# A change to a kernel

A Trainium2 kernel in raw Bass. Each change is traced through the code before it is run; then its result is given, and at the end why.

## The inputs

From the reference program:

~~~python
kernel_name = 'mk_gnn_resnorm_d2_gnn_r32_b1bfe8'
~~~

The reference program's inputs, by name, type and shape:

~~~text
x: float32 [3125, 16]
src: int32 [100000]
dst: int32 [100000]
edge_attr_16: float32 [100000, 16]
L0_gnn_W_msg: float32 [16, 256]
L0_gnn_b_msg: float32 [256]
L0_gnn_W_attn: float32 [16, 256]
L0_gnn_b_attn: float32 [256]
L1_gnn_eps1: float32 []
L1_gnn_w1a: float32 [16, 16]
L1_gnn_b1a: float32 [16]
L1_gnn_w1b: float32 [16, 16]
L1_gnn_b1b: float32 [16]
L1_gnn_eps2: float32 []
L1_gnn_w2a: float32 [16, 16]
L1_gnn_b2a: float32 [16]
L1_gnn_w2b: float32 [16, 16]
L1_gnn_b2b: float32 [16]
~~~

## The kernel

This version passes the check below. Parts that the changes do not touch are left out, as marked.

~~~python
from contextlib import ExitStack
import concourse.bass as bass
from concourse import mybir
F32 = mybir.dt.float32
BF16 = mybir.dt.bfloat16
FP16 = mybir.dt.float16
I32 = mybir.dt.int32
ALU = mybir.AluOpType
ACT = mybir.ActivationFunctionType
AX = mybir.AxisListType
P = 128
N = 3125
E = 100000
F = 16
C = F * F
NT = -(-N // P)
NP = NT * P
G = 8
GROUPS = (E + N * (G - 1)) // G
T = -(-GROUPS // (3 * P)) * 3
S = T * P
ROW = 102
KROWS = 100
SR = 256
SROWS = -(-E // SR)
STEPS = -(-(T + NT) // 3) * 3
WIN = 20
NW = NP // WIN
CW = WIN * NT
ET = -(-E // (2 * P)) * 2
BIG = 1.0e30
FAR = 3.0e38
FLAG = N
PREP = 8
PP = 125
PC = E // PP // PREP
EPS = 1e-5
BLOCKS = [(n0, min(512, NP - n0)) for n0 in range(0, NP, 512)]
NB = len(BLOCKS)
assert GROUPS <= S and PP * PC * PREP == E and NW % 2 == 0 and NW * WIN == NP
def ge(eng, sema, value):
    if not isinstance(value, int) or value > 0:
        eng.wait_ge(sema, value)
def program(nc, x, src, dst, ef, w_msg, b_msg, w_att, b_att, gin, out):
    with ExitStack() as ctx:
        def sem(name):
            return ctx.enter_context(nc.semaphore(name))
        def sb(name, shape, dt, at=ctx):
            return at.enter_context(nc.sbuf_tensor(name, shape, dt))
        def dram(name, shape, dt):
            return nc.dram_tensor(name, shape, dt).ap()
# ... lines 52 to 61 left out
        bank = [ctx.enter_context(nc.psum_tensor(f"bank{i}", [P, 512], F32)) for i in range(8)]
# ... lines 63 to 66 left out
        iota_key = sb("iota_key", [P, CW], FP16)
        iota_lo = sb("iota_lo", [P, P], FP16)
        ones_row = sb("ones_row", [1, P], F32)
        w500 = sb("w500", [P, NW], F32)
        wst = sb("wst", [KROWS, 2 * C], BF16)
        own_t = sb("own_t", [P, T], F32)
        est_i = sb("est_i", [P, T + 1], I32)
        empty = sb("empty", [P, T * G], I32)
        step_tile = sb("step_tile", [1, STEPS], I32)
        step_win = sb("step_win", [1, STEPS], I32)
        step_w128 = sb("step_w128", [P, STEPS], F32)
        win_pair = sb("win_pair", [1, NW + 1], I32)
        kb = sb("kb", [P, ET], F32)
        lo = sb("lo", [P, ET], BF16)
        setup = ExitStack()
        r_a = sb("r_a", [1, NP + 8], F32, setup)
        r_b = sb("r_b", [1, NP], F32, setup)
        r_c = sb("r_c", [1, NP], F32, setup)
        r_g = sb("r_g", [1, NP], F32, setup)
        r_i = sb("r_i", [1, NP], I32, setup)
        ef_in = sb("ef_in", [PP, 2, PC, F], F32, setup)
# ... lines 88 to 92 left out
        ones_t = sb("ones_t", [PP, N * F // PP], F32, setup)
        pad_end = sb("pad_end", [1, 8], F32, setup)
        pads_i = sb("pads_i", [1, SR], I32, setup)
        found_r = sb("found_r", [P, NT], F32, setup)
        found_i = sb("found_i", [P, NT], I32, setup)
        start_nm = sb("start_nm", [P, NT], F32, setup)
        start_t = sb("start_t", [NT, P], F32, setup)
        search = ExitStack()
        rl_i = sb("rl_i", [1, SROWS], I32, search)
        rl_f = sb("rl_f", [1, SROWS], F32, search)
        rl_b = sb("rl_b", [P, SROWS], F32, search)
        less = sb("less", [P, NT, SROWS], BF16, search)
        srow = sb("srow", [P, NT, SR], I32, search)
        search.close()
        tables = ExitStack()
        nm4 = sb("nm4", [NT, 4, P], F32, tables)
        slot_i = sb("slot_i", [P, NT], I32, tables)
        pay = sb("pay", [P, NT, 4], F32, tables)
        gt = sb("gt", [T, P, 4], F32, tables)
# ... lines 112 to 159 left out
        st1 = sb("st1", [P, NT], F32, level2)
        st2 = sb("st2", [P, NT], F32, level2)
        level2.close()
        levels.close()
        levelx = ExitStack()
        x_sb = sb("x_sb", [P, NT, F], F32, levelx)
        levelx.close()
        ginx = ExitStack()
        cnt = sb("cnt", [P, NT, NP], BF16, ginx)
        hot_lo = sb("hot_lo", [P, 2, P], BF16, ginx)
        hot_key = sb("hot_key", [P, 2, CW], BF16, ginx)
        zero_b = sb("zero_b", [P, CW], BF16, ginx)
        xs = sb("xs", [P, NT, 3, F], BF16, ginx)
        xr = sb("xr", [P, NT, F], F32, ginx)
        xt = sb("xt", [F, 512], F32, ginx)
        agg = sb("agg", [3 * F, 512], F32, ginx)
        ut = sb("ut", [F, 512], F32, ginx)
        gw = sb("gw", [3 * F, 2, F], F32, ginx)
        gwe = sb("gwe", [F, 2, F], F32, ginx)
        gb = sb("gb", [F, 2, F], F32, ginx)
# ... lines 180 to 182 left out
        ginx.close()
        (const_ready, pool_step, dve_step, in_x, in_last, in_src, pad_out, last_ready, last_bcast, rows_found, search_in,
         start_ready, start_turned, start_kept, start_out, row_in, row_ready, row_out, nm_in, nm_turned, scatter_ready,
         scattered, table_in, carry_ready, carry_turned, carry_scanned, carry_back, owner_ready, owner_out, owner_in,
         fence_ready, fence_out, owners_turned, tables_ready, w_in, w_split, w_out, wk_ready, wk_bcast, er_in, er_ready,
         er_turned, fill_ready, rows_high, rows_resid, rows_mid, rows_done, x_out, pre_fill, flag_done, tr_done, eft_done,
         mm_done, p1, p2, p3, exp_done, p5, sum_done, mtr_done, mev_done, sev_done, fence_in, scan_done, mc_done,
         mtb_done, sub_done, wexp_done, wmul_done, own_done, node_ps, node_add, ln_var, ln_sd, x1_ready, hot_ready,
         hot_used, win_ps, win_ev, gin_in, xs_ready, conv_ps, conv_ev, xt_ps, xt_ev, hid_ps, hid_ev, map2, lsm_e, lsm_s,
         lsm_l, y_ready, out_done, zero_ready, x_zero) = [sem(n) for n in (
             "const_ready pool_step dve_step in_x in_last in_src pad_out last_ready last_bcast rows_found search_in "
             "start_ready start_turned start_kept start_out row_in row_ready row_out nm_in nm_turned scatter_ready "
             "scattered table_in carry_ready carry_turned carry_scanned carry_back owner_ready owner_out owner_in "
             "fence_ready fence_out owners_turned tables_ready w_in w_split w_out wk_ready wk_bcast er_in er_ready "
             "er_turned fill_ready rows_high rows_resid rows_mid rows_done x_out pre_fill flag_done tr_done eft_done "
             "mm_done p1 p2 p3 exp_done p5 sum_done mtr_done mev_done sev_done fence_in scan_done mc_done "
             "mtb_done sub_done wexp_done wmul_done own_done node_ps node_add ln_var ln_sd x1_ready hot_ready "
             "hot_used win_ps win_ev gin_in xs_ready conv_ps conv_ev xt_ps xt_ev hid_ps hid_ev map2 lsm_e lsm_s "
             "lsm_l y_ready out_done zero_ready x_zero").split()]
        ef_ld = [sem(f"ef_ld{i}") for i in range(2)]
        rows_out = [sem(f"rows_out{i}") for i in range(2)]
        blk_in = [sem(f"blk_in{i}") for i in range(3)]
        h_in = [sem(f"h_in{i}") for i in range(3)]
        spill_out = [sem(f"spill_out{i}") for i in range(3)]
        md_in = [sem(f"md_in{i}") for i in range(3)]
        block = ctx.enter_context(nc.Block())
        @block.sync
        def _(sp):
            sp.wait_ge(const_ready, 4)
            with nc.allow_non_contiguous_dma(reason="the last destination of each search row"):
                sp.dma_start(rl_i[0:1, 0:SROWS - 1],
                             dst[0:(SROWS - 1) * SR].rearrange("(a r c) -> a r c", a=1, c=SR)[:, :, SR - 1]).then_inc(in_last, 16)
            last = E - (SROWS - 1) * SR
            sp.dma_start(dst_rows[0:SROWS - 1, :], dst[0:(SROWS - 1) * SR].rearrange("(r c) -> r c", c=SR)).then_inc(pad_out, 16)
            sp.dma_start(dst_rows[SROWS - 1:SROWS, 0:last], dst[(SROWS - 1) * SR:E].rearrange("(a c) -> a c", a=1)).then_inc(pad_out, 16)
            sp.dma_start(dst_rows[SROWS - 1:SROWS, last:SR], pads_i[0:1, 0:SR - last]).then_inc(pad_out, 16)
            sp.dma_start(x_table[0:N, :], x).then_inc(x_out, 16)
            sp.dma_start(x_table[FLAG:FLAG + N, :].rearrange("(p r) f -> p (r f)", p=PP), ones_t[:, :]).then_inc(x_out, 16)
            sp.dma_start(group_table.rearrange("(t p) k -> t (p k)", p=P), pads[0:T, 0:4 * P]).then_inc(x_out, 16)
            sp.dma_start(edge_rows[E:E + G, :].rearrange("(a e) r -> a (e r)", a=1),
                         pads[0:1, 0:G * ROW // 2].bitcast(BF16)).then_inc(x_out, 16)
            sp.wait_ge(start_kept, 1)
            sp.dma_start(start_row_d[0:NP].rearrange("(t p) -> t p", p=P), start_t[:, :]).then_inc(start_out, 16)
            sp.dma_start(start_row_d[NP:NP + 8].rearrange("(a p) -> a p", a=1), pad_end[0:1, :]).then_inc(start_out, 16)
            sp.wait_ge(start_out, 32)
            sp.dma_start(r_a[0:1, :], start_row_d.rearrange("(a p) -> a p", a=1)).then_inc(row_in, 16)
            sp.dma_start(r_b[0:1, :], start_row_d[1:NP + 1].rearrange("(a p) -> a p", a=1)).then_inc(row_in, 16)
            sp.wait_ge(row_ready, 1)
            sp.dma_start(g0_row_d.rearrange("(a p) -> a p", a=1), r_g[0:1, :]).then_inc(row_out, 16)
# ... lines 232 to 234 left out
            sp.dma_start(nm4[:, 1, :], slot_row_d.rearrange("(t p) -> t p", p=P)).then_inc(nm_in, 16)
            sp.dma_start(nm4[:, 2, :], start_row_d[1:NP + 1].rearrange("(t p) -> t p", p=P)).then_inc(nm_in, 16)
            sp.dma_start(nm4[:, 3, :], start_row_d[0:NP].rearrange("(t p) -> t p", p=P)).then_inc(nm_in, 16)
            sp.wait_ge(scattered, 16 * NT)
            sp.dma_start(gt[:, :, :], group_table.rearrange("(t p) k -> t p k", p=P)).then_inc(table_in, 16)
# ... lines 240 to 247 left out
            def spill(t, b):
                sp.wait_ge(sev_done, t + 1)
                sp.dma_start(group_sums[bass.ds(t, 1)].rearrange("a p c -> p (a c)"), spb[:, b, :]).then_inc(spill_out[b], 16)
            for t in range(3):
                spill(t, t)
# ... lines 253 to 260 left out
            def load(k, b):
                ge(sp, node_ps, k - 2)
                sp.nop(nofuse=True)
                tile = sp.value_load(step_tile[0:1, bass.ds(k, 1)], min_val=0, max_val=T - 1)
                sp.dma_start(md[:, b, :], group_sums[bass.ds(tile, 1)].rearrange("a p c -> p (a c)")).then_inc(md_in[b], 16)
# ... lines 266 to 289 left out
        def _(pool):
            done = [0]
            def link(ins):
                done[0] += 1
                ins.then_inc(pool_step, 1)
                pool.wait_ge(pool_step, done[0])
            def iota(t, pattern, channel=0):
                link(pool.iota(t, pattern, base=0, channel_multiplier=channel, allow_small_or_imprecise_dtypes=True))
# ... lines 298 to 333 left out
            for t in range(NT):
                pool.indirect_dma_start(group_table, bass.IndirectOffsetOnAxis(ap=slot_i[:, t:t + 1], axis=0),
                                        pay[:, t, :], None, bounds_check=S - 1, oob_is_err=False).then_inc(scattered, 16)
            pool.wait_ge(tables_ready, 1)
            base = done[0]
            def fetch(t, b):
                ge(pool, tr_done, t - 2)
                pool.nop(nofuse=True)
                pool.tensor_copy(estc[:, b:b + 1], est_i[:, bass.ds(t, 1)]).then_inc(pool_step, 1)
                pool.wait_ge(pool_step, base + 1 if isinstance(t, int) and t == 0 else base + 2 * t)
                pool.nop(nofuse=True)
                pool.indirect_dma_start(blk[:, b, :, :].rearrange("p g r -> p (g r)"), None, edge_rows,
                                        bass.IndirectOffsetOnAxis(ap=estc[:, b:b + 1], axis=0)).then_inc(blk_in[b], 16)
            def gather(t, b, i):
                pool.wait_ge(blk_in[b], 16 * (i + 1))
# ... lines 349 to 351 left out
                srcs = blk[:, b, :, :].rearrange("p g r -> p (g r)").bitcast(I32)\
                    .rearrange("p (g r) -> p g r", g=G)[:, :, KROWS // 2]
                pool.tensor_tensor(idxi[:, b, :], srcs, empty[:, bass.ds(t * G, G)], ALU.add).then_inc(pool_step, 1)
                pool.wait_ge(pool_step, base + 2 * t + 3)
                pool.nop(nofuse=True)
                for j in range(G):
                    pool.indirect_dma_start(hb[:, b, j, :], None, x_table,
                                            bass.IndirectOffsetOnAxis(ap=idxi[:, b, j:j + 1], axis=0)).then_inc(h_in[b], 16)
            fetch(0, 0)
            for t in range(3):
                fetch(t + 1, (t + 1) % 3)
                gather(t, t, 0)
            with pool.Fori(1, T // 3) as i:
                for b in range(3):
                    fetch(3 * i + b + 1, (b + 1) % 3)
                    gather(3 * i + b, b, i)
            pool.wait_ge(blk_in[0], 16 * (T // 3 + 1))
            pool.wait_ge(mc_done, STEPS)
            pool.memset(x_sb[:, :, :], 0.0).then_inc(x_zero, 1)
        @block.tensor
        def _(pe):
            pe.wait_ge(const_ready, 4)
            pe.wait_ge(last_ready, 1)
            pe.matmul(bank[0][:, 0:SROWS], ones_row[0:1, :], rl_f[0:1, :], start=True, stop=True).then_inc(last_bcast, 1)
            pe.wait_ge(start_ready, 1)
            pe.transpose(bank[1][0:NT, 0:P], start_nm[:, :], identf[:, :]).then_inc(start_turned, 1)
            pe.wait_ge(nm_in, 64)
            for k in range(4):
                mm = pe.transpose(bank[2][:, k * NT:(k + 1) * NT], nm4[:, k, :], identf[0:NT, 0:NT])
            mm.then_inc(nm_turned, 1)
            pe.wait_ge(wk_ready, 1)
            pe.matmul(bank[6][:, 0:STEPS], ones_row[0:1, :], kwin[0:1, :], start=True, stop=True).then_inc(wk_bcast, 1)
            pe.wait_ge(carry_ready, 1)
            pe.transpose(bank[3][0:4, 0:T], carry[:, :], identf[0:T, 0:T]).then_inc(carry_turned, 1)
# ... lines 386 to 399 left out
            def turn(t, b):
                pe.wait_ge(flag_done, t + 1)
                ge(pe, eft_done, t)
                for j in range(G):
                    mm = pe.transpose(turned[0:KROWS, j * P:(j + 1) * P], blk[:, b, j, 0:KROWS], identb[:, :])
                mm.then_inc(tr_done, 1)
            def message(t, b, j):
                if j == 0:
                    pe.wait_ge(eft_done, t + 1)
                ge(pe, p1, G * t + j - 3)
                pe.matmul(bank[j % 4][:, :], eft[:, b, j, :], wst[:, :], start=True, stop=True).then_inc(mm_done, 1)
            def total(t, b, j):
                if j == 0:
                    ge(pe, sev_done, t)
                if j % 4 == 0:
                    pe.wait_ge(p5, 2 * t + j // 4 + 1)
                mm = pe.matmul(bank[5][:, :], identf[:, :], em[:, b, j, :, :].rearrange("p a c -> p (a c)"),
                               start=(j == 0), stop=(j == G - 1))
                if j == G - 1:
                    mm.then_inc(sum_done, 1)
            def turn_max(t, b):
                pe.wait_ge(p2, 4 * t + 4)
                ge(pe, mev_done, t)
                for h in range(2):
                    mm = pe.transpose(bank[6][:, h * P:(h + 1) * P], spb[:, b, h * P:(h + 1) * P], identf[:, :])
                mm.then_inc(mtr_done, 1)
            def step(t, b, before=3, left=3):
                def totals(*slots):
                    for j in slots:
                        if before >= 2:
                            total(t - 2, (b + 1) % 3, j)
# ... lines 431 to 459 left out
            for t in (T - 2, T - 1):
                for j in range(G):
                    total(t, t % 3, j)
            def turn_back(k, b):
                pe.wait_ge(mc_done, k + 1)
                ge(pe, sub_done, k - 2)
                for h in range(2):
                    mm = pe.transpose(bank[b][:, h * P:(h + 1) * P], mc[:, b, h, :], identf[:, :])
                mm.then_inc(mtb_done, 1)
            def to_nodes(k, b):
                pe.wait_ge(wmul_done, k + 1)
                ge(pe, node_add, k - 2)
                pe.matmul(bank[3 + b][:, :], own_hot[:, b, :], md[:, b, C:3 * C], start=True, stop=True).then_inc(node_ps, 1)
            def join(k, b):
                turn_back(k, b)
                if not isinstance(k, int) or k > 0:
                    to_nodes(k - 1, (b + 2) % 3)
            for k in range(3):
                join(k, k)
            with pe.Fori(1, STEPS // 3) as i:
                for b in range(3):
                    join(3 * i + b, b)
            to_nodes(STEPS - 1, 2)
            pe.wait_ge(zero_ready, 1)
            def window(w, b):
                ge(pe, win_ev, w - 1)
                pe.nop(nofuse=True)
                first = pe.value_load(win_pair[0:1, bass.ds(w, 1)], min_val=0, max_val=ET // 2 - 1)
                last = pe.value_load(win_pair[0:1, bass.ds(w + 1, 1)], min_val=0, max_val=ET // 2 - 1)
                pe.matmul(bank[b][:, 0:CW], zero_b[:, 0:P], zero_b[:, :], start=True, stop=False)
                with pe.Fori(first, last + 1) as i:
                    for q in range(2):
                        pe.wait_ge(hot_ready, 2 * (i + w) + q + 1)
                        pe.matmul(bank[b][:, 0:CW], hot_lo[:, q, :], hot_key[:, q, :], start=False, stop=False).then_inc(hot_used, 1)
                pe.matmul(bank[b][:, 0:CW], zero_b[:, 0:P], zero_b[:, :], start=False, stop=True).then_inc(win_ps, 1)
            for w in range(2):
                window(w, w)
            with pe.Fori(1, NW // 2) as v:
                for b in range(2):
                    window(2 * v + b, b)
            pe.wait_ge(win_ev, NW)
            pe.wait_ge(gin_in, 16 * 16)
            for c in range(2):
                pe.wait_ge(xs_ready, c + 1)
                feat = (x1, hn)[c]
                for q, (n0, n) in enumerate(BLOCKS):
                    k = c * NB + q
                    ge(pe, xt_ev, k)
                    for t in range(n0 // P, (n0 + n) // P):
# ... lines 509 to 518 left out
                    pe.matmul(bank[6][0:F, 0:n], gw[:, c, :], agg[:, 0:n], start=True, stop=False)
                    pe.matmul(bank[6][0:F, 0:n], gwe[:, c, :], xt[:, 0:n], start=False, stop=True).then_inc(hid_ps, 1)
                    pe.wait_ge(hid_ev, k + 1)
                    for t in range(n0 // P, (n0 + n) // P):
# ... lines 523 to 526 left out
        def _(act):
            ef_v = ef.rearrange("(p c e) f -> p c (e f)", p=PP, c=PREP)
            rows_v = edge_rows[0:E, :].rearrange("(p c e) r -> p c (e r)", p=PP, c=PREP)
            act.dma_start(src_i[:, :, :], src.rearrange("(p c e) -> p c e", p=PP, c=PREP)).then_inc(in_src, 16)
            for c in range(2):
                act.dma_start(ef_in[:, c, :, :].rearrange("p e f -> p (e f)"), ef_v[:, c]).then_inc(ef_ld[c], 16)
            act.wait_ge(pre_fill, 2)
            for c in range(PREP):
# ... lines 535 to 537 left out
                act.activation(rows[:, b, :, 0:3 * F].rearrange("p e (k f) -> p e k f", k=3),
                               ef_in[:, b, :, :].unsqueeze(2).to_broadcast([PP, PC, 3, F]), ACT.Copy).then_inc(rows_high, 1)
                act.wait_ge(rows_resid, c + 1)
                act.activation(rows[:, b, :, 3 * F:5 * F].rearrange("p e (k f) -> p e k f", k=2),
                               resid[:, :, :].unsqueeze(2).to_broadcast([PP, PC, 2, F]), ACT.Copy).then_inc(rows_mid, 1)
                if c + 2 < PREP:
                    act.wait_ge(rows_high, c + 1)
# ... lines 545 to 565 left out
            def flags(t, b, i):
                act.wait_ge(blk_in[b], 16 * (i + 1))
                act.nop(nofuse=True)
                act.activation(blk[:, b, :, KROWS - 1], empty[:, bass.ds(t * G, G)], ACT.Copy).then_inc(flag_done, 1)
            def keep_turned(t, b):
                act.wait_ge(tr_done, t + 1)
                ge(act, mm_done, G * (t - 2))
                act.activation(eft[:, b, :, :].rearrange("p g e -> p (g e)"), turned[0:KROWS, :], ACT.Copy).then_inc(eft_done, 1)
            def exps(t, b):
                for q in range(2):
                    act.wait_ge(p3, 2 * t + q + 1)
                    act.activation(em[:, b, 4 * q:4 * q + 4, 0, :], em[:, b, 4 * q:4 * q + 4, 0, :], ACT.Exp).then_inc(exp_done, 1)
            def keep_max(t, b):
                act.wait_ge(mtr_done, t + 1)
                act.nop(nofuse=True)
                act.activation(mt[:, :, bass.ds(t * P, P)], bank[6][:, 0:2 * P].rearrange("p (h g) -> p h g", h=2),
                               ACT.Copy).then_inc(mev_done, 1)
            def keep_sums(t, b, i):
                act.wait_ge(sum_done, t + 1)
                ge(act, spill_out[b], 16 * i)
                act.activation(spb[:, b, C:3 * C], bank[5][:, :], ACT.Copy).then_inc(sev_done, 1)
            def step(t, b, i, before=3, left=3):
                if left >= 2:
                    keep_turned(t + 2, (b + 2) % 3)
                if before >= 1:
                    keep_max(t - 1, (b + 2) % 3)
                if before >= 2:
                    keep_sums(t - 2, (b + 1) % 3, i - 1 if b < 2 else i)
                exps(t, b)
                if left >= 3:
                    flags(t + 3, b, i + 1)
# ... lines 597 to 611 left out
            def maxima(k, b):
                ge(act, mtb_done, k - 2)
                act.nop(nofuse=True)
                tile = act.value_load(step_tile[0:1, bass.ds(k, 1)], min_val=0, max_val=T - 1)
                act.nop(nofuse=True)
                act.activation(mc[:, b, :, :], mt[:, :, bass.ds(tile * P, P)], ACT.Copy).then_inc(mc_done, 1)
            def factors(k, b):
                act.wait_ge(sub_done, k + 1)
                act.activation(md[:, b, 0:C], md[:, b, 0:C], ACT.Exp).then_inc(wexp_done, 1)
# ... lines 621 to 625 left out
            with act.Fori(1, STEPS // 3 - 1) as i:
                for b in range(3):
                    maxima(3 * i + b + 2, (b + 2) % 3)
                    factors(3 * i + b, b)
            maxima(STEPS - 1, 2)
            for b in range(3):
                factors(STEPS - 3 + b, b)
            act.wait_ge(ln_var, 1)
            act.activation(st2[:, :], st1[:, :], ACT.Sqrt).then_inc(ln_sd, 1)
            with act.Fori(0, NW // 2) as v:
                for b in range(2):
                    act.wait_ge(win_ps, 2 * v + b + 1)
                    act.nop(nofuse=True)
                    act.activation(cnt[:, :, bass.ds((2 * v + b) * WIN, WIN)],
                                   bank[b][:, 0:CW].rearrange("p (n h) -> p h n", h=NT), ACT.Copy).then_inc(win_ev, 1)
            for c in range(2):
                for q, (n0, n) in enumerate(BLOCKS):
                    k = c * NB + q
                    act.wait_ge(xt_ps, k + 1)
                    ge(act, hid_ps, k)
                    act.activation(xt[:, 0:n], bank[4][0:F, 0:n], ACT.Copy).then_inc(xt_ev, 1)
                    act.wait_ge(conv_ps, k + 1)
                    act.activation(agg[:, 0:n], bank[5][0:3 * F, 0:n], ACT.Copy).then_inc(conv_ev, 1)
                    act.wait_ge(hid_ps, k + 1)
                    ge(act, map2, k)
                    act.activation(ut[:, 0:n], bank[6][0:F, 0:n], ACT.Relu, bias=gba[:, c:c + 1]).then_inc(hid_ev, 1)
            act.wait_ge(lsm_e, 1)
            act.activation(hn[:, :, :], hn2[:, :, :], ACT.Exp).then_inc(lsm_s, 1)
            act.wait_ge(lsm_e, 2)
            act.activation(st2[:, :], st1[:, :], ACT.Ln).then_inc(lsm_l, 1)
            act.wait_ge(ln_var, 2)
            act.activation(st2[:, :], st1[:, :], ACT.Sqrt).then_inc(ln_sd, 1)
        @block.vector
        def _(dve):
            done = [0]
            def link(ins):
                done[0] += 1
                ins.then_inc(dve_step, 1)
                dve.wait_ge(dve_step, done[0])
            dve.wait_ge(const_ready, 4)
            dve.wait_ge(in_last, 16)
            dve.tensor_copy(rl_f[:, :], rl_i[:, :]).then_inc(last_ready, 1)
            dve.wait_ge(last_bcast, 1)
            link(dve.tensor_copy(rl_b[:, :], bank[0][:, 0:SROWS]))
            link(dve.tensor_tensor(less[:, :, :], rl_b[:, :].unsqueeze(1).to_broadcast([P, NT, SROWS]),
                                   node_id[:, :].unsqueeze(2).to_broadcast([P, NT, SROWS]), ALU.is_lt))
            link(dve.tensor_reduce(found_r[:, :], less[:, :, :], AX.X, ALU.add))
            dve.tensor_copy(found_i[:, :], found_r[:, :]).then_inc(rows_found, 1)
            dve.wait_ge(in_src, 16)
            def split_rows(c):
                b = c % 2
                dve.wait_ge(rows_high, c + 1)
                ge(dve, rows_mid, c)
                ge(dve, rows_done, 2 * c)
                dve.tensor_tensor(resid[:, :, :], ef_in[:, b, :, :], rows[:, b, :, 0:F], ALU.subtract).then_inc(rows_resid, 1)
                dve.tensor_copy(rows[:, b, :, :].rearrange("p e r -> p (e r)").bitcast(I32)
                                .rearrange("p (e r) -> p e r", e=PC)[:, :, KROWS // 2], src_i[:, c, :]).then_inc(rows_done, 1)
                dve.wait_ge(rows_mid, c + 1)
                dve.tensor_tensor(rows[:, b, :, 5 * F:6 * F], resid[:, :, :], rows[:, b, :, 3 * F:4 * F],
                                  ALU.subtract).then_inc(rows_done, 1)
            for c in range(3):
                split_rows(c)
# ... lines 688 to 691 left out
            dve.scalar_tensor_tensor(out=start_nm[:, :], in0=found_r[:, :], scalar=float(SR), in1=start_nm[:, :],
                                     op0=ALU.mult, op1=ALU.add).then_inc(start_ready, 1)
            dve.wait_ge(start_turned, 1)
            dve.tensor_copy(start_t[:, :], bank[1][0:NT, 0:P]).then_inc(start_kept, 1)
            for c in range(3, 6):
                split_rows(c)
            dve.wait_ge(row_in, 32)
            link(dve.tensor_tensor(r_c[:, :], r_b[:, :], r_a[:, 0:NP], ALU.subtract))
            link(dve.tensor_scalar(r_i[:, :], r_c[:, :], float(G - 1), None, ALU.add))
            link(dve.tensor_scalar(r_i[:, :], r_i[:, :], 3, None, ALU.arith_shift_right))
            link(dve.tensor_copy(r_b[:, :], r_i[:, :]))
            link(dve.tensor_scalar(r_c[:, :], r_c[:, :], 0.0, float(2 * S), ALU.is_equal, ALU.mult))
            link(dve.tensor_tensor_scan(r_g[:, :], r_b[:, :], r_b[:, :], 0.0, ALU.add, ALU.max))
            link(dve.tensor_copy(r_i[0:1, 0:NT], r_g[0:1, P - 1:NP:P]))
            link(dve.tensor_scalar(r_i[0:1, 0:NT], r_i[0:1, 0:NT], 7, None, ALU.arith_shift_right))
            link(dve.tensor_copy(win_pair[:, :], r_a[0:1, 0:NP + 1:WIN]))
            link(dve.tensor_scalar(win_pair[:, :], win_pair[:, :], 8, None, ALU.arith_shift_right))
            link(dve.tensor_tensor(r_g[:, :], r_g[:, :], r_b[:, :], ALU.subtract))
            dve.tensor_tensor(r_c[:, :], r_c[:, :], r_g[:, :], ALU.add).then_inc(row_ready, 1)
            for c in range(6, PREP):
                split_rows(c)
            dve.wait_ge(fill_ready, 3)
            link(dve.tensor_copy(kt_f[:, :], r_i[0:1, 0:NT]))
            link(dve.tensor_tensor(kt_f[:, :], kt_f[:, :], kst[:, 0:NT], ALU.add))
            link(dve.tensor_tensor(kcmp[:, :, :], kt_f[:, :].unsqueeze(1).to_broadcast([1, STEPS, NT]),
                                   kst[:, :].unsqueeze(2).to_broadcast([1, STEPS, NT]), ALU.is_lt))
# ... lines 718 to 720 left out
            link(dve.tensor_scalar(step_tile[:, :], kst[:, :], float(T - 1), None, ALU.min))
            dve.tensor_scalar(kwin[:, :], kwin[:, :], float(P), None, ALU.mult).then_inc(wk_ready, 1)
            dve.wait_ge(nm_turned, 1)
            nmv = bank[2][:, 0:4 * NT].rearrange("p (k t) -> p k t", k=4)
# ... lines 725 to 732 left out
            link(dve.tensor_copy(wh[:, 1, :], wf[:, :]))
            dve.tensor_tensor(wh[:, 2, :], wf[:, :], wh[:, 1, :], ALU.subtract).then_inc(w_split, 1)
            dve.wait_ge(er_in, 96)
            link(dve.tensor_scalar(eh[:, :, :], er[:, 0, :, :], 7, None, ALU.arith_shift_right))
# ... lines 737 to 746 left out
            link(dve.tensor_copy(carry_r[:, 1:T + 1], bank[3][0:4, 0:T]))
            dve.tensor_tensor_scan(carry_r[:, :], carry_r[:, :], carry_r[:, :], 0.0, ALU.max, ALU.max).then_inc(carry_scanned, 1)
            dve.wait_ge(carry_back, 1)
            link(dve.tensor_copy(carry_b[:, :], bank[4][0:T, 0:4]))
            for k in range(3):
                link(dve.tensor_scalar(gs[:, k, :], gs[:, k, :], carry_b[:, k:k + 1], None, ALU.max))
            dve.tensor_scalar(gs[:, 3, :], gs[:, 3, :], carry_b[:, 3:4], None, ALU.max).then_inc(owner_ready, 1)
            dve.wait_ge(owner_in, 16)
            link(dve.tensor_tensor(own_p[:, :], own_p[:, :], gs[:, 0, :], ALU.not_equal))
            dve.tensor_scalar(fence_r[:, :], own_p[:, :], -FAR, None, ALU.mult).then_inc(fence_ready, 1)
            dve.wait_ge(owners_turned, 1)
            link(dve.tensor_copy(gm[:, :, :], bank[5][:, 0:4 * T].rearrange("p (k t) -> p k t", k=4)))
# ... lines 759 to 778 left out
            def scores(t, b, i):
                dve.wait_ge(h_in[b], 16 * G * (i + 1))
                ge(dve, sum_done, t - 2)
                for j in range(G):
                    dve.wait_ge(mm_done, G * t + j + 1)
                    dve.tensor_tensor(em[:, b, j, :, :].rearrange("p a (i o) -> p a i o", i=F),
                                      bank[j % 4][:, :].rearrange("p (a i o) -> p a i o", a=2, i=F),
                                      hb[:, b, j, :].unsqueeze(1).unsqueeze(3).to_broadcast([P, 2, F, F]),
                                      ALU.mult).then_inc(p1, 1)
            def weigh(t, b, q):
                dve.wait_ge(exp_done, 2 * t + q + 1)
                dve.tensor_tensor(em[:, b, 4 * q:4 * q + 4, 1, :], em[:, b, 4 * q:4 * q + 4, 1, :],
                                  em[:, b, 4 * q:4 * q + 4, 0, :], ALU.mult).then_inc(p5, 1)
# ... lines 792 to 824 left out
            def tile_factors(k, b, i):
                tile = dve.value_load(step_tile[0:1, bass.ds(k, 1)], min_val=0, max_val=T - 1)
                ge(dve, node_ps, k - 2)
                dve.nop(nofuse=True)
                dve.tensor_scalar(own_hot[:, b, :], iotaf[:, :], step_w128[:, bass.ds(k, 1)], own_t[:, bass.ds(tile, 1)],
                                  ALU.add, ALU.is_equal).then_inc(own_done, 1)
                dve.wait_ge(md_in[b], 16 * (i + 1))
                dve.wait_ge(mtb_done, k + 1)
                dve.tensor_tensor(md[:, b, 0:C], md[:, b, 0:C], bank[b][:, 0:C], ALU.subtract).then_inc(sub_done, 1)
            def scale(k, b):
                dve.wait_ge(wexp_done, k + 1)
                dve.wait_ge(own_done, k + 1)
                sums = md[:, b, C:3 * C].rearrange("p (a c) -> p a c", a=2)
                dve.tensor_tensor(sums, sums, md[:, b, 0:C].unsqueeze(1).to_broadcast([P, 2, C]), ALU.mult).then_inc(wmul_done, 1)
            def add_nodes(k, b):
                win = dve.value_load(step_win[0:1, bass.ds(k, 1)], min_val=0, max_val=NT)
                dve.wait_ge(node_ps, k + 1)
                ge(dve, node_add, k)
                dve.nop(nofuse=True)
                node = acc[:, bass.ds(win, 1), :].rearrange("p a c -> p (a c)")
                dve.tensor_tensor(node, node, bank[3 + b][:, :], ALU.add).then_inc(node_add, 1)
            def join(k, b, i):
                tile_factors(k, b, i)
                if not isinstance(k, int) or k >= 1:
                    scale(k - 1, (b + 2) % 3)
                if not isinstance(k, int) or k >= 2:
                    add_nodes(k - 2, (b + 1) % 3)
# ... lines 852 to 857 left out
            for b in (1, 2):
                add_nodes(STEPS - 3 + b, b)
            dve.wait_ge(node_add, STEPS)
            den = acc[:, 0:NT, 0:C]
            num = acc[:, 0:NT, C:2 * C]
# ... lines 863 to 868 left out
            def layernorm(result, n, ready):
                link(dve.tensor_reduce(st1[:, :], hn2[:, :, :], AX.X, ALU.add))
                link(dve.tensor_scalar(st1[:, :], st1[:, :], 1.0 / F, None, ALU.mult))
                link(dve.tensor_tensor(hn2[:, :, :], hn2[:, :, :], st1[:, :].unsqueeze(2).to_broadcast([P, NT, F]), ALU.subtract))
                link(dve.tensor_tensor(hn[:, :, :], hn2[:, :, :], hn2[:, :, :], ALU.mult))
                link(dve.tensor_reduce(st1[:, :], hn[:, :, :], AX.X, ALU.add))
                link(dve.tensor_scalar(st1[:, :], st1[:, :], 1.0 / F, EPS, ALU.mult, ALU.add))
                dve.sem_inc(ln_var, 1)
                dve.wait_ge(ln_sd, n)
                link(dve.reciprocal(st2[:, :], st2[:, :]))
                link(dve.tensor_tensor(result[:, :, :], hn2[:, :, :], st2[:, :].unsqueeze(2).to_broadcast([P, NT, F]), ALU.mult))
                dve.sem_inc(ready, 1)
            layernorm(x1, 1, x1_ready)
            dve.memset(zero_b[:, :], 0.0).then_inc(zero_ready, 1)
            dve.memset(hot_lo[:, :, :], 0.0).then_inc(hot_used, 2)
            with dve.Fori(0, NW) as w:
                first = dve.value_load(win_pair[0:1, bass.ds(w, 1)], min_val=0, max_val=ET // 2 - 1)
                last = dve.value_load(win_pair[0:1, bass.ds(w + 1, 1)], min_val=0, max_val=ET // 2 - 1)
                with dve.Fori(first, last + 1) as i:
                    for q in range(2):
                        dve.wait_ge(hot_used, 2 * (i + w) + q + 1)
                        dve.nop(nofuse=True)
                        dve.tensor_scalar(hot_lo[:, q, :], iota_lo[:, :], lo[:, bass.ds(2 * i + q, 1)], None, ALU.is_equal)
                        dve.tensor_scalar(hot_key[:, q, :], iota_key[:, :], w500[:, bass.ds(w, 1)], kb[:, bass.ds(2 * i + q, 1)],
                                          ALU.add, ALU.is_equal).then_inc(hot_ready, 1)
            dve.wait_ge(win_ev, NW)
            dve.wait_ge(gin_in, 16 * 16)
            link(dve.tensor_scalar(geps[:, :], geps[:, :], 1.0, None, ALU.add))
            for c in range(2):
                link(dve.tensor_scalar(gwe[:, c, :], gwe[:, c, :], geps[:, c:c + 1], None, ALU.mult))
            hps = bank[7][:, 0:NT * F].rearrange("p (t f) -> p t f", f=F)
            for c, feat in enumerate((x1, hn)):
                link(dve.tensor_copy(xs[:, :, 0, :], feat[:, :, :]))
                link(dve.tensor_tensor(xr[:, :, :], feat[:, :, :], xs[:, :, 0, :], ALU.subtract))
                link(dve.tensor_copy(xs[:, :, 1, :], xr[:, :, :]))
                dve.tensor_tensor(xs[:, :, 2, :], xr[:, :, :], xs[:, :, 1, :], ALU.subtract).then_inc(xs_ready, 1)
                dve.wait_ge(map2, (c + 1) * NB)
                if c == 0:
# ... lines 907 to 909 left out
            dve.tensor_tensor(hn2[:, :, :], hn2[:, :, :], st1[:, :].unsqueeze(2).to_broadcast([P, NT, F]),
                              ALU.subtract).then_inc(lsm_e, 1)
            dve.wait_ge(lsm_s, 1)
            dve.tensor_reduce(st1[:, :], hn[:, :, :], AX.X, ALU.add).then_inc(lsm_e, 1)
            dve.wait_ge(lsm_l, 1)
            link(dve.tensor_tensor(hn2[:, :, :], hn2[:, :, :], st2[:, :].unsqueeze(2).to_broadcast([P, NT, F]), ALU.subtract))
            link(dve.tensor_tensor(hn2[:, :, :], hn2[:, :, :], x1[:, :, :], ALU.add))
            layernorm(hn, 2, y_ready)
def kernel(**inputs):
# ... lines 919 to 923 left out
    for name, value in inputs.items():
# ... lines 925 to 928 left out
        a[name] = nc.dram_tensor(f"in_{name}", v.shape, mybir.dt.from_np(v.dtype), kind="ExternalInput").ap()
    out = nc.dram_tensor("out_0", (N, F), F32, kind="ExternalOutput").ap()
# ... lines 931 to 936 left out
~~~

## The check

Each version is built for the chip and then run in the instruction-level simulator with its race detector on. The run must end, and the outputs must be finite and agree with the reference within bounds. A version can fail by a data race, a semaphore race, a deadlock, NaN or inf, wrong values, a read of memory that it has not written, or a refusal by the build. The simulator fills memory that was never written with NaN and refuses most reads of bytes that still belong to an earlier tile.

## Change 1, to the kernel above

~~~diff
--- before.py
+++ after.py
@@ -27,7 +27,9 @@
 WIN = 20
 NW = NP // WIN
 CW = WIN * NT
-ET = -(-E // (2 * P)) * 2
+EU = 3
+UNITS = -(-E // (EU * P))
+ET = UNITS * EU
 BIG = 1.0e30
 FAR = 3.0e38
 FLAG = N
@@ -37,7 +39,7 @@
 EPS = 1e-5
 BLOCKS = [(n0, min(512, NP - n0)) for n0 in range(0, NP, 512)]
 NB = len(BLOCKS)
-assert GROUPS <= S and PP * PC * PREP == E and NW % 2 == 0 and NW * WIN == NP
+assert GROUPS <= S and PP * PC * PREP == E and NW % 4 == 0 and NW * WIN == NP
 def ge(eng, sema, value):
     if not isinstance(value, int) or value > 0:
         eng.wait_ge(sema, value)
@@ -75,7 +77,7 @@
         step_tile = sb("step_tile", [1, STEPS], I32)
         step_win = sb("step_win", [1, STEPS], I32)
         step_w128 = sb("step_w128", [P, STEPS], F32)
-        win_pair = sb("win_pair", [1, NW + 1], I32)
+        win_unit = sb("win_unit", [1, NW + 1], I32)
         kb = sb("kb", [P, ET], F32)
         lo = sb("lo", [P, ET], BF16)
         setup = ExitStack()
@@ -99,7 +101,7 @@
         start_t = sb("start_t", [NT, P], F32, setup)
         search = ExitStack()
         rl_i = sb("rl_i", [1, SROWS], I32, search)
-        rl_f = sb("rl_f", [1, SROWS], F32, search)
+        rl_f = sb("rl_f", [1, max(SROWS, 3 * (NW + 1))], F32, search)
         rl_b = sb("rl_b", [P, SROWS], F32, search)
         less = sb("less", [P, NT, SROWS], BF16, search)
         srow = sb("srow", [P, NT, SR], I32, search)
@@ -166,8 +168,8 @@
         levelx.close()
         ginx = ExitStack()
         cnt = sb("cnt", [P, NT, NP], BF16, ginx)
-        hot_lo = sb("hot_lo", [P, 2, P], BF16, ginx)
-        hot_key = sb("hot_key", [P, 2, CW], BF16, ginx)
+        hot_lo = sb("hot_lo", [P, EU, P], BF16, ginx)
+        hot_key = sb("hot_key", [P, EU, CW], BF16, ginx)
         zero_b = sb("zero_b", [P, CW], BF16, ginx)
         xs = sb("xs", [P, NT, 3, F], BF16, ginx)
         xr = sb("xr", [P, NT, F], F32, ginx)
@@ -189,7 +191,7 @@
          mm_done, p1, p2, p3, exp_done, p5, sum_done, mtr_done, mev_done, sev_done, fence_in, scan_done, mc_done,
          mtb_done, sub_done, wexp_done, wmul_done, own_done, node_ps, node_add, ln_var, ln_sd, x1_ready, hot_ready,
          hot_used, win_ps, win_ev, gin_in, xs_ready, conv_ps, conv_ev, xt_ps, xt_ev, hid_ps, hid_ev, map2, lsm_e, lsm_s,
-         lsm_l, y_ready, out_done, zero_ready, x_zero) = [sem(n) for n in (
+         lsm_l, y_ready, out_done, zero_ready, x_zero, lo_ready) = [sem(n) for n in (
              "const_ready pool_step dve_step in_x in_last in_src pad_out last_ready last_bcast rows_found search_in "
              "start_ready start_turned start_kept start_out row_in row_ready row_out nm_in nm_turned scatter_ready "
              "scattered table_in carry_ready carry_turned carry_scanned carry_back owner_ready owner_out owner_in "
@@ -198,13 +200,16 @@
              "mm_done p1 p2 p3 exp_done p5 sum_done mtr_done mev_done sev_done fence_in scan_done mc_done "
              "mtb_done sub_done wexp_done wmul_done own_done node_ps node_add ln_var ln_sd x1_ready hot_ready "
              "hot_used win_ps win_ev gin_in xs_ready conv_ps conv_ev xt_ps xt_ev hid_ps hid_ev map2 lsm_e lsm_s "
-             "lsm_l y_ready out_done zero_ready x_zero").split()]
+             "lsm_l y_ready out_done zero_ready x_zero lo_ready").split()]
         ef_ld = [sem(f"ef_ld{i}") for i in range(2)]
         rows_out = [sem(f"rows_out{i}") for i in range(2)]
         blk_in = [sem(f"blk_in{i}") for i in range(3)]
         h_in = [sem(f"h_in{i}") for i in range(3)]
         spill_out = [sem(f"spill_out{i}") for i in range(3)]
         md_in = [sem(f"md_in{i}") for i in range(3)]
+        def window_units(engine, v):
+            return nc.values_load_multi_w_load_instructions(win_unit[0:1, bass.ds(4 * v, 5)], [engine], min_val=0,
+                                                            max_val=UNITS - 1)[1]
         block = ctx.enter_context(nc.Block())
         @block.sync
         def _(sp):
@@ -368,11 +373,22 @@
             pool.wait_ge(blk_in[0], 16 * (T // 3 + 1))
             pool.wait_ge(mc_done, STEPS)
             pool.memset(x_sb[:, :, :], 0.0).then_inc(x_zero, 1)
+            pool.wait_ge(zero_ready, 1)
+            with pool.Fori(0, NW // 4) as v:
+                units = window_units(mybir.EngineType.Pool, v)
+                for b in range(4):
+                    w = 4 * v + b
+                    with pool.Fori(units[b], units[b + 1] + 1) as i:
+                        pool.wait_ge(hot_used, EU * (i + w + 1))
+                        pool.nop(nofuse=True)
+                        pool.tensor_tensor(hot_lo[:, :, :], iota_lo[:, :].unsqueeze(1).to_broadcast([P, EU, P]),
+                                           lo[:, bass.ds(EU * i, EU)].unsqueeze(2).to_broadcast([P, EU, P]),
+                                           ALU.is_equal).then_inc(lo_ready, 1)
         @block.tensor
         def _(pe):
             pe.wait_ge(const_ready, 4)
             pe.wait_ge(last_ready, 1)
-            pe.matmul(bank[0][:, 0:SROWS], ones_row[0:1, :], rl_f[0:1, :], start=True, stop=True).then_inc(last_bcast, 1)
+            pe.matmul(bank[0][:, 0:SROWS], ones_row[0:1, :], rl_f[0:1, 0:SROWS], start=True, stop=True).then_inc(last_bcast, 1)
             pe.wait_ge(start_ready, 1)
             pe.transpose(bank[1][0:NT, 0:P], start_nm[:, :], identf[:, :]).then_inc(start_turned, 1)
             pe.wait_ge(nm_in, 64)
@@ -470,33 +486,36 @@
                 pe.wait_ge(wmul_done, k + 1)
                 ge(pe, node_add, k - 2)
                 pe.matmul(bank[3 + b][:, :], own_hot[:, b, :], md[:, b, C:3 * C], start=True, stop=True).then_inc(node_ps, 1)
-            def join(k, b):
-                turn_back(k, b)
-                if not isinstance(k, int) or k > 0:
-                    to_nodes(k - 1, (b + 2) % 3)
+            def join(k, b, more=True):
+                if more:
+                    turn_back(k + 1, (b + 1) % 3)
+                to_nodes(k, b)
+            turn_back(0, 0)
             for k in range(3):
                 join(k, k)
-            with pe.Fori(1, STEPS // 3) as i:
+            with pe.Fori(1, STEPS // 3 - 1) as i:
                 for b in range(3):
                     join(3 * i + b, b)
-            to_nodes(STEPS - 1, 2)
+            for b in range(3):
+                join(STEPS - 3 + b, b, b < 2)
             pe.wait_ge(zero_ready, 1)
-            def window(w, b):
-                ge(pe, win_ev, w - 1)
-                pe.nop(nofuse=True)
-                first = pe.value_load(win_pair[0:1, bass.ds(w, 1)], min_val=0, max_val=ET // 2 - 1)
-                last = pe.value_load(win_pair[0:1, bass.ds(w + 1, 1)], min_val=0, max_val=ET // 2 - 1)
-                pe.matmul(bank[b][:, 0:CW], zero_b[:, 0:P], zero_b[:, :], start=True, stop=False)
-                with pe.Fori(first, last + 1) as i:
-                    for q in range(2):
-                        pe.wait_ge(hot_ready, 2 * (i + w) + q + 1)
-                        pe.matmul(bank[b][:, 0:CW], hot_lo[:, q, :], hot_key[:, q, :], start=False, stop=False).then_inc(hot_used, 1)
-                pe.matmul(bank[b][:, 0:CW], zero_b[:, 0:P], zero_b[:, :], start=False, stop=True).then_inc(win_ps, 1)
-            for w in range(2):
-                window(w, w)
-            with pe.Fori(1, NW // 2) as v:
-                for b in range(2):
-                    window(2 * v + b, b)
+            def windows(v):
+                units = window_units(mybir.EngineType.PE, v)
+                for b in range(4):
+                    w = 4 * v + b
+                    ge(pe, win_ev, w - 3)
+                    pe.nop(nofuse=True)
+                    pe.matmul(bank[b][:, 0:CW], zero_b[:, 0:P], zero_b[:, :], start=True, stop=False)
+                    with pe.Fori(units[b], units[b + 1] + 1) as i:
+                        for q in range(EU):
+                            if q == 0:
+                                pe.wait_ge(lo_ready, i + w + 1)
+                            pe.wait_ge(hot_ready, EU * (i + w) + q + 1)
+                            pe.matmul(bank[b][:, 0:CW], hot_lo[:, q, :], hot_key[:, q, :], start=False, stop=False).then_inc(hot_used, 1)
+                    pe.matmul(bank[b][:, 0:CW], zero_b[:, 0:P], zero_b[:, :], start=False, stop=True).then_inc(win_ps, 1)
+            windows(0)
+            with pe.Fori(1, NW // 4) as v:
+                windows(v)
             pe.wait_ge(win_ev, NW)
             pe.wait_ge(gin_in, 16 * 16)
             for c in range(2):
@@ -632,11 +651,11 @@
                 factors(STEPS - 3 + b, b)
             act.wait_ge(ln_var, 1)
             act.activation(st2[:, :], st1[:, :], ACT.Sqrt).then_inc(ln_sd, 1)
-            with act.Fori(0, NW // 2) as v:
-                for b in range(2):
-                    act.wait_ge(win_ps, 2 * v + b + 1)
+            with act.Fori(0, NW // 4) as v:
+                for b in range(4):
+                    act.wait_ge(win_ps, 4 * v + b + 1)
                     act.nop(nofuse=True)
-                    act.activation(cnt[:, :, bass.ds((2 * v + b) * WIN, WIN)],
+                    act.activation(cnt[:, :, bass.ds((4 * v + b) * WIN, WIN)],
                                    bank[b][:, 0:CW].rearrange("p (n h) -> p h n", h=NT), ACT.Copy).then_inc(win_ev, 1)
             for c in range(2):
                 for q, (n0, n) in enumerate(BLOCKS):
@@ -664,7 +683,7 @@
                 dve.wait_ge(dve_step, done[0])
             dve.wait_ge(const_ready, 4)
             dve.wait_ge(in_last, 16)
-            dve.tensor_copy(rl_f[:, :], rl_i[:, :]).then_inc(last_ready, 1)
+            dve.tensor_copy(rl_f[:, 0:SROWS], rl_i[:, :]).then_inc(last_ready, 1)
             dve.wait_ge(last_bcast, 1)
             link(dve.tensor_copy(rl_b[:, :], bank[0][:, 0:SROWS]))
             link(dve.tensor_tensor(less[:, :, :], rl_b[:, :].unsqueeze(1).to_broadcast([P, NT, SROWS]),
@@ -704,8 +723,12 @@
             link(dve.tensor_tensor_scan(r_g[:, :], r_b[:, :], r_b[:, :], 0.0, ALU.add, ALU.max))
             link(dve.tensor_copy(r_i[0:1, 0:NT], r_g[0:1, P - 1:NP:P]))
             link(dve.tensor_scalar(r_i[0:1, 0:NT], r_i[0:1, 0:NT], 7, None, ALU.arith_shift_right))
-            link(dve.tensor_copy(win_pair[:, :], r_a[0:1, 0:NP + 1:WIN]))
-            link(dve.tensor_scalar(win_pair[:, :], win_pair[:, :], 8, None, ALU.arith_shift_right))
+            wstart, wq, wt = (rl_f[:, k * (NW + 1):(k + 1) * (NW + 1)] for k in range(3))
+            link(dve.tensor_copy(wstart, r_a[0:1, 0:NP + 1:WIN]))
+            link(dve.tensor_scalar(win_unit[:, :], wstart, 1.0 / (EU * P), None, ALU.mult))
+            link(dve.tensor_copy(wq, win_unit[:, :]))
+            link(dve.scalar_tensor_tensor(out=wt, in0=wq, scalar=float(EU * P), in1=wstart, op0=ALU.mult, op1=ALU.is_gt))
+            link(dve.tensor_tensor(win_unit[:, :], wq, wt, ALU.subtract))
             link(dve.tensor_tensor(r_g[:, :], r_g[:, :], r_b[:, :], ALU.subtract))
             dve.tensor_tensor(r_c[:, :], r_c[:, :], r_g[:, :], ALU.add).then_inc(row_ready, 1)
             for c in range(6, PREP):
@@ -880,17 +903,17 @@
                 dve.sem_inc(ready, 1)
             layernorm(x1, 1, x1_ready)
             dve.memset(zero_b[:, :], 0.0).then_inc(zero_ready, 1)
-            dve.memset(hot_lo[:, :, :], 0.0).then_inc(hot_used, 2)
-            with dve.Fori(0, NW) as w:
-                first = dve.value_load(win_pair[0:1, bass.ds(w, 1)], min_val=0, max_val=ET // 2 - 1)
-                last = dve.value_load(win_pair[0:1, bass.ds(w + 1, 1)], min_val=0, max_val=ET // 2 - 1)
-                with dve.Fori(first, last + 1) as i:
-                    for q in range(2):
-                        dve.wait_ge(hot_used, 2 * (i + w) + q + 1)
-                        dve.nop(nofuse=True)
-                        dve.tensor_scalar(hot_lo[:, q, :], iota_lo[:, :], lo[:, bass.ds(2 * i + q, 1)], None, ALU.is_equal)
-                        dve.tensor_scalar(hot_key[:, q, :], iota_key[:, :], w500[:, bass.ds(w, 1)], kb[:, bass.ds(2 * i + q, 1)],
-                                          ALU.add, ALU.is_equal).then_inc(hot_ready, 1)
+            dve.sem_inc(hot_used, EU)
+            with dve.Fori(0, NW // 4) as v:
+                units = window_units(mybir.EngineType.DVE, v)
+                for b in range(4):
+                    w = 4 * v + b
+                    with dve.Fori(units[b], units[b + 1] + 1) as i:
+                        for q in range(EU):
+                            dve.wait_ge(hot_used, EU * (i + w) + q + 1)
+                            dve.nop(nofuse=True)
+                            dve.tensor_scalar(hot_key[:, q, :], iota_key[:, :], w500[:, bass.ds(w, 1)],
+                                              kb[:, bass.ds(EU * i + q, 1)], ALU.add, ALU.is_equal).then_inc(hot_ready, 1)
             dve.wait_ge(win_ev, NW)
             dve.wait_ge(gin_in, 16 * 16)
             link(dve.tensor_scalar(geps[:, :], geps[:, :], 1.0, None, ALU.add))
~~~

### Trace

1. The diff in order.
 - Constants: `EU = 3`, `UNITS = 261`, `ET = 783` (was 782). The assert asks `NW % 4 == 0`.
 - `win_pair` becomes `win_unit` [1,161] I32. `rl_f` grows to [1,483]. `hot_lo`/`hot_key` get three slots.
 - New semaphore `lo_ready`, new helper `window_units`.
 - Pool gains a loop writing `hot_lo`.
 - PE: the `rl_f` matmul is sliced, `join` is reordered (banks 0-5), and windows rotate over banks 0-3.
 - ACT evacuates four banks per trip.
 - DVE: slice of `rl_f`; unit indices computed in `rl_f`; `hot_lo` memset replaced by `sem_inc(hot_used, EU)`; only `hot_key` built.

2. Constants. 260·384 = 99840 and 261·384 = 100224, so UNITS = 261 and ET = 783. NP = 25·128 = 3200, NW = 160, CW = 500, and 160 % 4 = 0. Highest column read is 3·260+2 = 782, inside 783. Whether column 782 of `kb` and `lo` is filled lies in left-out lines (among them 759 to 778 and the `er` loads). Those shapes may follow ET, and nothing printed contradicts it. This stays a residual risk.

3. Space. `kb` grows 4 bytes per partition, `lo` 2. In `ginx`, `hot_lo` goes 512 to 768 bytes and `hot_key` 2000 to 3000. Printed `ginx` tensors add to roughly 175 KB, mostly `cnt` at 160000, with about 17 KB of constants outside: well below about 208 KiB. `rl_f` adds 368 bytes in the search phase. The levels total cannot be formed from the printed lines, and its growth is 6 bytes.

4. `rl_f` reuse. Question: does `rl_f` still own its bytes when `wstart, wq, wt` are written, since `search.close()` has run? `tables` starts at the same base: `nm4` covers 0-2048, then `slot_i`, `pay`, `gt` up to about 4.6 KB, while `rl_f` covers about 1568-3500 on partition 0. So there is real overlap.
 `nm4` DMAs are issued by SP after `sp.wait_ge(row_ready, 1)`, and `row_ready` comes from the `r_c` add that follows every linked `rl_f` operation. `slot_i` and `pay` need turned `nm4` data, and `gt` waits `scattered`. The earlier PE read of `rl_f` ended before `dve.wait_ge(last_bcast, 1)`. Each value read is written first: `wstart` by the copy, `wq` from `win_unit`, `wt` by the compare. Writers in left-out lines cannot be seen, but the four tensors at the head of `tables` fill this byte range.

5. Unit arithmetic. start·(1/384) is converted to int32 and copied back; `wt` is (wq·384 > start), then subtracted. Start 230: a nearest conversion gives 1, 384 > 230, result 0. Start 100000: 260.4 gives 260, 99840 is not greater, result 260 = UNITS-1. A truncating conversion could at worst give k-1 for start exactly 384k; then the window ending there still needs only unit k-1, and the one starting there merely sees an additional unit. Start 0 gives 0. All values lie in the declared range, and `ds(4*v,5)` at v = 39 reads 156..160 of 161.

6. Trip numbering. Window w runs units[w]..units[w+1] inclusive, so trips before it are units[w]+w, and trip u = i+w everywhere. Every window makes at least one trip because starts are sorted. A boundary unit seen by two windows counts once, since `w500` plus `iota_key` matches `kb` in one window only.

7. `hot_used`. Starts at 3 by `dve.sem_inc(hot_used, EU)`. Trip 0: DVE waits 1, 2, 3 and Pool waits 3, all met. PE waits `lo_ready` ≥ 1 and `hot_ready` ≥ 1, 2, 3, then its three matmuls bring it to 6.
 Trip 1: DVE slot 0 waits 4, which is exactly the trip-0 slot-0 matmul; Pool waits 6, all trip-0 matmuls. Middle trip 200: Pool waits 603 = 3 + 600. Last trip u = 260+159 = 419: Pool waits 1260 and DVE up to 1260, supplied by 3 + 3·419. No slot is overwritten before its reader finishes.
 Could DVE and PE increments both satisfy a wait? No matmul increment can precede `hot_ready`, which DVE raises after its own `sem_inc`; after that only PE increments, in program order as the Trainium skill states for matmuls. The count is unambiguous.

8. `lo_ready`. One Pool increment per trip covers all three slots; PE waits `i + w + 1` at q = 0, before reading slot 0, and later slots follow in its order. The increment sits on the `tensor_tensor`, so it is raised on completion across the eight cores. Consecutive Pool trips never read another core's partitions, so the Trainium skill's warning that Pool instructions are no barrier between cores has nothing to bite on.

9. Removed memset of `hot_lo`. It ordered the first write after old users of those bytes and raised `hot_used`. Now Pool waits `zero_ready`, raised by the `zero_b` memset after `layernorm(x1, 1, x1_ready)`, which comes after `node_add` reached STEPS. The level tensors on those bytes are done by then, PE included through `node_ps`. The PE needs no zeros, as Pool writes all [P,3,128] before each use. `lo` was written by DVE earlier and `iota_lo` by a linked Pool iota; `win_unit` was linked on DVE, so both Pool and PE see it through `zero_ready`.

10. Is the Pool operand legal? All operands are in SBUF, as Pool has no PSUM access. Shapes agree at [128,3,128]; `iota_lo` is fp16 with a zero step, `lo` bf16 with a zero inner step, output bf16. Values 0..127 are exact in both. The Trainium skill gives elementwise computation on GpSimd in fp32 and names no ban on mixed input types or comparison, though it does not say positively that this pair is allowed. A small build risk remains.

11. `window_units`. Five values per engine, index `[1]` of the result, used as `Fori` bounds. What the helper returns is the builder's matter and cannot be settled here; `units[b + 1]` for b = 3 needs the fifth value, which is loaded.

12. PE `join`. Old order: tb0, tb1, tn0, tb2, tn1, ... tb146, tn145, tn146. New: tb0, then join(0) = tb1, tn0, and so on; the loop i = 1..47 covers k = 3..143, then 144, 145 with `more`, and 146 without. STEPS = 147. Bank arguments agree: (b+1)%3 for k+1. The instruction order is identical, with identical waits.

13. Windows and banks. w = 0..3 skip the wait. w = 4 waits `win_ev` ≥ 1, meaning window 0 left bank 0; w = 159 waits 156, window 155 in bank 3. ACT waits `win_ps` ≥ w+1 and writes `cnt` columns 20w..20w+19, up to 3199. Banks 2 and 3 held `turn_back` and `to_nodes` results, read by DVE before `node_add` was complete and thus before `zero_ready`. Each group opens with a `start=True` matmul over the same 500 columns in its own bank, so no other open group's bits are cleared.

14. Deadlock check. Pool reaches its new loop after `x_zero`, so the `x` load DVE needs is not held up. DVE does not wait for Pool in the loop directly; PE needs both, and both need only previous PE trips. The chain advances trip by trip. `gin` tensors shift by about 1250 bytes, and their load gate is left out.

15. Weighing. No printed line fails. The riskiest new access is the Pool write of single-buffered `hot_lo`, closed by `pool.wait_ge(hot_used, EU * (i + w + 1))` on one side and `pe.wait_ge(lo_ready, i + w + 1)` on the other. Remaining doubts are the unseen fill of column 782, the mixed-type comparison on Pool and the multi-value load. A pass is the expected outcome.

Verdict before the run: it passes the check (chance of passing: 77 in 100).

### Result

The version was refused by the build.

~~~text
AssertionError: tensor_tensor on nc.gpsimd: is_equal with in0 dt.float16, in1 dt.bfloat16 and out dt.bfloat16 has no Pool-engine datapath: with a floating-point out the Pool engine runs only pow, or add, subtract and mult on floating-point inputs (neuron-cc: NCC_IBIR766 "the Pool engine only supports pow/add/subtract/mult for float TensorTensor", or NCC_IXCG966 / NCC_IXCG083 when in0 is a 32- or 64-bit integer); use nc.vector.tensor_tensor
  line 955, in kernel: program(nc, a["x"], a["src"], a["dst"], a["edge_attr_16"], a["L0_gnn_W_msg"], a["L0_gnn_b_msg"],
  line 294, in program: @block.gpsimd
  line 384, in _: pool.tensor_tensor(hot_lo[:, :, :], iota_lo[:, :].unsqueeze(1).to_broadcast([P, EU, P]),
~~~

## Trying a fix

The build refuses the new `pool.tensor_tensor(hot_lo[:, :, :], ...)`: `is_equal` with in0 float16 (`iota_lo`), in1 bfloat16 (the slice of `lo`) and out bfloat16 (`hot_lo`). With a floating-point output, Pool's two-tensor form runs only pow, or add, subtract and mult. Step 10 doubted the pairing but left it as a small risk. The change set this off by folding DVE's one-column `tensor_scalar` into a two-tensor compare on Pool. A repair needs the same one-hot in a form that Pool runs. The two-tensor compare could move to DVE, as the message suggests, but that would undo the handover of `hot_lo` to Pool. So Pool takes three `tensor_scalar` compares, their scalars first copied to float32. The other printed `pool.tensor_tensor` is an int32 add and stays.

~~~diff
--- before.py
+++ after.py
@@ -171,4 +171,5 @@
         hot_lo = sb("hot_lo", [P, EU, P], BF16, ginx)
         hot_key = sb("hot_key", [P, EU, CW], BF16, ginx)
+        lo_unit = sb("lo_unit", [P, EU], F32, ginx)
         zero_b = sb("zero_b", [P, CW], BF16, ginx)
         xs = sb("xs", [P, NT, 3, F], BF16, ginx)
@@ -382,7 +383,10 @@
                         pool.wait_ge(hot_used, EU * (i + w + 1))
                         pool.nop(nofuse=True)
-                        pool.tensor_tensor(hot_lo[:, :, :], iota_lo[:, :].unsqueeze(1).to_broadcast([P, EU, P]),
-                                           lo[:, bass.ds(EU * i, EU)].unsqueeze(2).to_broadcast([P, EU, P]),
-                                           ALU.is_equal).then_inc(lo_ready, 1)
+                        pool.tensor_copy(lo_unit[:, :], lo[:, bass.ds(EU * i, EU)]).then_inc(pool_step, 1)
+                        pool.wait_ge(pool_step, i + w + (base + 2 * T + 2))
+                        pool.nop(nofuse=True)
+                        for q in range(EU):
+                            pool.tensor_scalar(hot_lo[:, q, :], iota_lo[:, :], lo_unit[:, q:q + 1], None,
+                                               ALU.is_equal).then_inc(lo_ready, 1)
         @block.tensor
         def _(pe):
@@ -509,6 +513,5 @@
                     with pe.Fori(units[b], units[b + 1] + 1) as i:
                         for q in range(EU):
-                            if q == 0:
-                                pe.wait_ge(lo_ready, i + w + 1)
+                            pe.wait_ge(lo_ready, EU * (i + w) + q + 1)
                             pe.wait_ge(hot_ready, EU * (i + w) + q + 1)
                             pe.matmul(bank[b][:, 0:CW], hot_lo[:, q, :], hot_key[:, q, :], start=False, stop=False).then_inc(hot_used, 1)
~~~

The refused form is gone. `pool_step` stands at `base + 2 * T + 1` after T + 1 fetches and T gathers, so trip `i + w` waits for its own copy. `lo_ready` rises by 3 per trip and PE waits slot by slot; the `hot_used` wait also protects `lo_unit`, whose earlier readers precede those matmuls. It costs 12 bytes per partition. The risks are a Pool rule against `tensor_scalar` compares and a fault in the window loops that the refusal hid. Chance of passing: 70 in 100.

The patched version passed the check.

The pass confirms the cause: the build takes `is_equal` on Pool as `tensor_scalar` with a bf16 output, and no second fault showed. The patch cures the fault for the check; the patched version was not run on a chip. `hot_lo` stays on Pool, but one instruction per trip becomes four, with a `pool_step` wait. Whether the float32 copy was needed was not tested alone. The count of `pool_step` passes over left-out lines 349 to 351.

## Why change 1 failed

The rule comes from the message: on Pool, the two-tensor form with a floating-point output has a short list of operations, and a comparison is not on it. Mixing fp16 with bf16 is not what it objects to. Before the change both one-hots were built by `dve.tensor_scalar` on the Vector engine, so the rule did not apply. The passing run shows that the limit does not extend to Pool's `tensor_scalar` form, at least with a float32 scalar.

On a chip. The build refuses this version, so no program exists and nothing reaches a chip.

The trace in hindsight. Step 10 went wrong. It visited the right instruction, found "no ban on mixed input types or comparison", and carried on with "A small build risk remains". It checked memory, shapes and exactness, but took the operation itself as available because nothing forbade it, and it aimed half its doubt at the mixed types, which are not the cause. The printed code offered a warning: the change moves `is_equal` from `dve.tensor_scalar` to a Pool `tensor_tensor` with a bf16 output, while the one Pool `tensor_tensor` printed before the change is an integer add. Someone who knows Pool's operation list could have decided it from that line. The patched version passes with the comparison still on Pool, so the form of the instruction mattered, not the engine alone.

Step 15 repeated the doubt as "the mixed-type comparison on Pool" and ranked it behind a semaphore pairing on `hot_lo`. Its "No printed line fails" is false: the Pool `tensor_tensor` that it lists among the doubts is a printed line, and the build refuses it.

To carry over. When a change moves an elementwise operation to the Pool engine, check the instruction form, the ALU operation and the output type together: by this message, a Pool `tensor_tensor` with a floating-point output runs only pow, or add, subtract and mult on floating-point inputs, so a comparison such as `is_equal` is refused, while the run shows the build taking it as a Pool `tensor_scalar`.
